# A change to a kernel

A Trainium2 kernel in raw Bass. Each change is traced through the code before it is run; then its result is given, and at the end why.

## The inputs

From the reference program:

~~~python
kernel_name = 'mk_gnn_preln_d4_gnn_r32_32d014'
~~~

The reference program's inputs, by name, type and shape:

~~~text
x: float32 [3125, 128]
src: int32 [50000]
dst: int32 [50000]
edge_type_474: int32 [50000]
edge_weight1: float32 [50000, 1]
L0_gnn_q_w0: float32 [128, 128]
L0_gnn_q_b0: float32 [128]
L0_gnn_k_w0: float32 [128, 128]
L0_gnn_k_b0: float32 [128]
L0_gnn_v_w0: float32 [128, 128]
L0_gnn_v_b0: float32 [128]
L0_gnn_s_w0: float32 [128, 128]
L0_gnn_s_b0: float32 [128]
L0_gnn_q_w1: float32 [128, 128]
L0_gnn_q_b1: float32 [128]
L0_gnn_k_w1: float32 [128, 128]
L0_gnn_k_b1: float32 [128]
L0_gnn_v_w1: float32 [128, 128]
L0_gnn_v_b1: float32 [128]
L0_gnn_s_w1: float32 [128, 128]
L0_gnn_s_b1: float32 [128]
L1_gnn_W1: float32 [128, 128]
L1_gnn_att_src1: float32 [1, 128]
L1_gnn_att_dst1: float32 [1, 128]
L1_gnn_b1: float32 [128]
L1_gnn_W2: float32 [128, 128]
L1_gnn_att_src2: float32 [1, 128]
L1_gnn_att_dst2: float32 [1, 128]
L1_gnn_b2: float32 [128]
L2_gnn_W_qkv: float32 [384, 128]
L2_gnn_W_out: float32 [128, 128]
L3_gnn_rel_emb: float32 [475, 128]
L3_gnn_w_edge: float32 [128, 128]
L3_gnn_w_node: float32 [128, 128]
L3_gnn_w_comp: float32 [128, 128]
~~~

## The kernel

This version passes the check below. Parts that the changes do not touch are left out, as marked.

~~~python
import concourse.bass as bass
from concourse import mybir
from contextlib import ExitStack
N, D, E = 3125, 128, 50000
P = 128
NTL = -(-N // P)
# ... lines 7 to 21 stand in the diff
    ("gat", 1, 128, 132, True, "dst"),
    ("gat", 1, 128, 132, True, "dst"),
# ... lines 24 to 26 left out
def done(count):
    return count + 1 + CR
def build(nc, a, out):
    f32, bf16, i32 = mybir.dt.float32, mybir.dt.bfloat16, mybir.dt.int32
    ALU = mybir.AluOpType
    ACT = mybir.ActivationFunctionType
    X = mybir.AxisListType.X
    rec_dram = {k: nc.dram_tensor(f"rec_{k}", (P * TILES, 4), i32).ap() for k in ("dst", "src")}
    table = [nc.dram_tensor(f"table_{n}", (NPAD, l[3]), f32).ap() for n, l in enumerate(LAYERS)]
    with ExitStack() as ctx:
        def sb(name, shape, dt=f32, c=ctx):
            return c.enter_context(nc.sbuf_tensor(name, shape, dt))
        def sem(name):
            return ctx.enter_context(nc.semaphore(name))
        ident = sb("ident", [P, P])
        ident_bf = sb("ident_bf", [P, P], bf16)
        big_ident = sb("big_ident", [P, P], bf16)
        iota_row = sb("iota_row", [P, P])
# ... lines 45 to 51 stand in the diff
        s_chain = sem("s_chain")
        s_npb = sem("s_npb")
# ... lines 54 to 59 left out
        with ExitStack() as part:
            def sp_(name, shape, dt=f32):
                return sb(name, shape, dt, part)
# ... lines 63 to 73 stand in the diff
            offs = sp_("offs", [EP, NTL])
            tc_i = sp_("tc_i", [P, NTL], i32)
            tc_f = sp_("tc_f", [P, NTL])
            te_f = sp_("te_f", [P, NTL])
            pos_f = sp_("pos_f", [EP, EC])
            pos_i = sp_("pos_i", [EP, EC], i32)
            lo_i = sp_("lo_i", [EP, EC], i32)
# ... lines 81 to 87 stand in the diff
            st_rec = sp_("st_rec", [EP, 2, SB, 4], i32)
            ps_before = part.enter_context(nc.psum_tensor("ps_before", [P, NTL], f32))
            ps_total = part.enter_context(nc.psum_tensor("ps_total", [P, NTL], f32))
# ... lines 91 to 93 left out
            def _(sp):
# ... lines 95 to 101 left out
                sp.wait_ge(s_scat[1], 2 * (EC // (2 * SB)) * SB * 16)
# ... lines 103 to 106 left out
            def _(pool):
                nc.gpsimd.iota(iota_row[:], [[1, P]], base=0, channel_multiplier=0,
# ... lines 109 to 115 stand in the diff
                pool.wait_ge(s_const, 5)
                nc.gpsimd.memset(fill[:, :, 1:2], 2 * P).then_inc(s_const, 1)
                nc.gpsimd.affine_select(out=ident[:], in_=ones_row[:], compare_op=ALU.is_equal, fill=0.0, base=0,
                                        pattern=[[-1, P]], channel_multiplier=1).then_inc(s_const, 1)
                nc.gpsimd.affine_select(out=before[:], in_=ones_row[:], compare_op=ALU.is_gt, fill=0.0, base=0,
                                        pattern=[[1, P]], channel_multiplier=-1).then_inc(s_const, 1)
                pool.wait_ge(s_fill, 32)
                for q, k in enumerate(("dst", "src")):
                    pool.wait_ge(s_pos, q + 1)
                    half = EC // (2 * SB)
                    def scatter(m, h, reused):
                        if reused:
                            pool.wait_ge(s_scat[h], m * (SB * 16) + q * half * SB * 16)
                        cols = bass.ds(m * (2 * SB) + h * SB, SB)
# ... lines 130 to 133 left out
                        for c in range(SB):
                            nc.gpsimd.indirect_dma_start(
                                out=rec_dram[k][:, :],
                                out_offset=bass.IndirectOffsetOnAxis(ap=st_idx[:, h, c:c + 1], axis=0),
# ... lines 138 to 144 left out
            def _(pe):
# ... lines 146 to 150 left out
            def _(dve):
                count = [0]
                def link(ins):
                    count[0] += 1
                    ins.then_inc(s_chain, 1)
                    dve.wait_ge(s_chain, count[0])
# ... lines 157 to 162 left out
                for q, k in enumerate(("dst", "src")):
                    key, other = keys[:, col[k], :], keys[:, 1 - col[k], :]
# ... lines 165 to 174 left out
                    link(nc.vector.tensor_tensor_scan(cum[:].rearrange("p b c -> p (b c)"), flat_hot, flat_hot,
                                                      0.0, ALU.add, ALU.max))
                    link(nc.vector.tensor_copy(last[:, 1:NTL + 1], cum[:, :, EC - 1]))
# ... lines 178 to 190 stand in the diff
                    link(nc.vector.tensor_tensor(cum[:], cum[:], offs[:].unsqueeze(2).broadcast_to([EP, NTL, EC]),
                                                 ALU.add))
# ... lines 193 to 195 left out
                    link(nc.vector.tensor_scalar(lo_i[:], pos_i[:], P - 1, None, ALU.bitwise_and))
                    link(nc.vector.tensor_scalar(hi_i[:], pos_i[:], 7, None, ALU.logical_shift_right))
# ... lines 198 to 205 stand in the diff
                dve.wait_ge(s_rec, 32)
                for k in ("dst", "src"):
                    link(nc.vector.tensor_copy(local[k][:], rec[k][:, :, 1]))
        HEAD = {n: l[1] for n, l in enumerate(LAYERS)}
        WMAX = 3 * (P + 1)
        XN = sb("XN", [P, NTL, D])
        HN = sb("HN", [P, NTL, D])
        QN = sb("QN", [P, NTL, D])
        SK = sb("SK", [P, NTL, D + 4])
        ARENA = sb("ARENA", [P, NTL * 136 + NTL * 256])
        MX = sb("MX", [P, NTL, 8])
# ... lines 217 to 226 left out
        HS = sb("HS", [P, 2, 3, P])
        HT = sb("HT", [P, 2, 3, P])
        idx = sb("idx", [P, UN, BT], i32)
# ... lines 230 to 238 stand in the diff
        ST = sb("ST", [96, 2, P], bf16)
# ... lines 240 to 257 stand in the diff
        ps_pj = psum[4:6]
        names = ("idx_ready rel_ready gather_issued oh_ready ohtps_ready oht_ready nm_ready qe_ready prod_ready pair_ready "
                 "s_ready hi_ready rem_ready s3_ready stps_ready st_ready sb_ready sb_read mt_ready ca_ready "
                 "m_ready me_ready dif_ready sub_ready a_ready co_ready wv_ready ct_ready scaled acc_ready ur_ready").split()
        S = {n: sem(n) for n in names}
        gathered = [sem(f"gathered{k}") for k in range(UN)]
# ... lines 264 to 277 left out
        s_end = sem("s_end")
# ... lines 279 to 313 stand in the diff
            n_in = 0
# ... lines 315 to 328 left out
            for l, (kind, _, _, width, _, _) in enumerate(LAYERS):
                sp.wait_ge(s_tw, l + 1)
                src = {"conv": KV, "qkv": KV, "gat": SK[:], "kg": HN[:]}[kind]
# ... lines 332 to 339 left out
        def _(pool):
# ... lines 341 to 353 left out
            def h_tile(t):
                return HN[:, bass.ds(t, 1), :]
# ... lines 356 to 382 stand in the diff
        def _(act):
# ... lines 384 to 386 left out
            def evacuate_ht(j, par, parts=1):
                act.wait_ge(s_htps, j + 3)
                act.wait_ge(s_pj, j + 1)
                nc.scalar.activation(HT[:, par, 0:parts, :],
                                     ps_ht[par][:, 0:parts * P].rearrange("p (a b) -> p a b", a=parts),
                                     ACT.Copy).then_inc(s_ht, 1)
            def node_tiles(base, parts=1):
# ... lines 394 to 396 left out
                evacuate_ht(base + NTL - 1, 0, parts)
# ... lines 398 to 435 stand in the diff
            node_tiles(NTL)
# ... lines 437 to 462 left out
            nc.scalar.activation(PR[:, 0, 0:3, :], ps_pj[0][:, 0:3 * P].rearrange("p (a b) -> p a b", a=3),
# ... lines 464 to 470 stand in the diff
                for i in range(parts):
                    last = nc.tensor.transpose(ps_ht[par][:, i * P:(i + 1) * P], HS[:, par, i, :], ident[:])
                last.then_inc(s_htps, 1)
                pe.wait_ge(s_ht, j + 3)
                pe.wait_ge(s_pjr, j + 1)
                for i in range(parts):
                    last = nc.tensor.matmul(ps_pj[par][:, i * P:i * P + width], HT[:, par, i, :], w(i),
                                            start=True, stop=True)
                last.then_inc(s_pj, 1)
            def node_tiles(base, w, parts, width):
# ... lines 481 to 483 left out
                node_tile(base + NTL - 1, 0, w, parts, width)
# ... lines 485 to 496 stand in the diff
                    for t in range(BT):
                        last = nc.tensor.transpose(ps_oht[:, t * P:(t + 1) * P], OH[:, k, t, :], ident[:])
# ... lines 499 to 569 stand in the diff
                softmax_layer(q)
            node_tiles(5 * NTL, lambda i: WOUT[:], 1, D)
            softmax_layer(5)
# ... lines 573 to 579 stand in the diff
                ins.then_inc(s_node, 1)
                dve.wait_ge(s_node, count[0])
# ... lines 582 to 607 left out
            def normalised_heads(l, guard_add):
# ... lines 609 to 625 left out
                else:
                    for i in range(h):
                        link(nc.vector.tensor_tensor(s[:, :, i, 0:c], s[:, :, i, 0:c], over(NW[:, :, i]), ALU.mult))
# ... lines 629 to 649 stand in the diff
                        nc.vector.tensor_tensor(PR[:, 0], qe, g[:, :, 0:D], ALU.mult).then_inc(S["prod_ready"], 1)
                        dve.wait_ge(S["prod_ready"], done(gb(l) + n))
                        nc.vector.tensor_reduce(SC[:, par, :, :].rearrange("p t h -> p (t h)"),
                                                PR[:, 0].rearrange("p t (h c) -> p (t h) c", h=h),
                                                X, ALU.add).then_inc(S["s_ready"], 1)
                    elif kind == "gat":
                        nc.vector.tensor_tensor(PR[:, 0, :, 0:1], qe[:, :, 0:1], g[:, :, D:D + 1],
                                                ALU.add).then_inc(S["prod_ready"], 1)
                        dve.wait_ge(S["prod_ready"], done(gb(l) + n))
                        nc.vector.scalar_tensor_tensor(s, PR[:, 0, :, 0:1], 0.2, PR[:, 0, :, 0:1],
                                                       ALU.mult, ALU.max).then_inc(S["s_ready"], 1)
                    else:
                        nc.vector.tensor_tensor(PR[:, 0], qe, g[:, :, D:2 * D], ALU.mult)
                        nc.vector.tensor_tensor(PR[:, 1], qe, g[:, :, 0:D], ALU.mult).then_inc(S["prod_ready"], 1)
                        dve.wait_ge(S["prod_ready"], done(gb(l) + n))
                        nc.vector.tensor_reduce(SC[:, par, :, 0], PR[:, 0], X, ALU.add)
                        nc.vector.tensor_reduce(SC[:, par, :, 1], PR[:, 1], X, ALU.add).then_inc(S["pair_ready"], 1)
# ... lines 667 to 672 stand in the diff
                        r = SR[:, par, 0:BT * h].rearrange("p (t h) -> p t h", h=h)
                        nc.vector.tensor_copy(s3[:, :, 0:h], s).then_inc(S["hi_ready"], 1)
                        dve.wait_ge(S["hi_ready"], done(mb(l) + n))
                        nc.vector.tensor_tensor(r, s, s3[:, :, 0:h], ALU.subtract).then_inc(S["rem_ready"], 1)
                        dve.wait_ge(S["rem_ready"], done(2 * (mb(l) + n)))
                        nc.vector.tensor_copy(s3[:, :, h:2 * h], r).then_inc(S["rem_ready"], 1)
                        dve.wait_ge(S["rem_ready"], done(2 * (mb(l) + n) + 1))
                        nc.vector.tensor_tensor(s3[:, :, 2 * h:3 * h], r, s3[:, :, h:2 * h],
                                                ALU.subtract).then_inc(S["s3_ready"], 1)
# ... lines 682 to 722 stand in the diff
                                wv[:, t, :, c:c + 1].broadcast_to([P, h, c]), ALU.mult)
                    elif h == 1:
# ... lines 725 to 779 stand in the diff
                link(nc.vector.memset(MX[:], -BIG))
            for s in S.values():
                dve.sem_inc(s, CR)
            dve.sem_inc(s_ht, 2)
            dve.sem_inc(s_htps, 2)
            dve.sem_inc(s_pj, 2)
            dve.sem_inc(s_pjr, 2)
# ... lines 787 to 884 left out
        for kind in ("W4", "B4"):
# ... lines 886 to 900 left out
~~~

## The check

Each version is built for the chip and then run in the instruction-level simulator with its race detector on. The run must end, and the outputs must be finite and agree with the reference within bounds. A version can fail by a data race, a semaphore race, a deadlock, NaN or inf, wrong values, a read of memory that it has not written, or a refusal by the build. The simulator fills memory that was never written with NaN and refuses most reads of bytes that still belong to an earlier tile.

## Change 1, to the kernel above

~~~diff
--- before.py
+++ after.py
@@ -7,15 +7,18 @@
 TAIL = N - (NTL - 1) * P
 NPAD = NTL * P
 EP, EC = 125, 400
-TILES = 416
 BT = 4
-NB = TILES // BT
+SLOTS = BT * P
+NB = (E + NTL * (SLOTS - 1)) // SLOTS
+TILES = NB * BT
 UN = 4
+LOOPS = (NB - 3) // UN
 BIG = float(2.0 ** 100)
 TINY = 1e-30
 CR = 8
 NREL = 475
-assert EP * EC == E and TILES % (BT * UN) == 0 and TILES >= (E + NTL * (P - 1)) // P
+SHIFT = SLOTS.bit_length() - 1
+assert EP * EC == E and SLOTS == 1 << SHIFT and NB - 1 - LOOPS * UN >= 2
 LAYERS = [
     ("conv", 8, 16, 256, True, "dst"),
     ("conv", 8, 16, 256, True, "dst"),
@@ -45,7 +48,7 @@
         ones_row = sb("ones_row", [P, P])
         rec = {k: sb(f"rec_sb_{k}", [P, TILES, 4], i32) for k in ("dst", "src")}
         local = {k: sb(f"local_{k}", [P, TILES]) for k in ("dst", "src")}
-        gid = {k: sb(f"gid_{k}", [P, TILES], i32) for k in ("dst", "src")}
+        gid = {k: sb(f"gid_{k}", [P, NB], i32) for k in ("dst", "src")}
         s_const = sem("s_const")
         s_load = sem("s_load")
         s_fill = sem("s_fill")
@@ -63,11 +66,11 @@
             keys = sp_("keys", [EP, 3, EC], i32)
             cum = sp_("cum", [EP, NTL, EC])
             hot = sp_("hot", [EP, NTL, EC])
-            cmp = sp_("cmp", [P, TILES, NTL])
+            cmp = sp_("cmp", [P, NB, NTL])
             bin_i = sp_("bin_i", [EP, EC], i32)
             bin_f = sp_("bin_f", [EP, EC])
             iota_bin = sp_("iota_bin", [P, NTL])
-            iota_tile = sp_("iota_tile", [P, TILES])
+            iota_batch = sp_("iota_batch", [P, NB])
             before = sp_("before", [P, P])
             last = sp_("last", [EP, NTL + 1])
             n_bin = sp_("n_bin", [EP, NTL])
@@ -81,7 +84,7 @@
             hi_i = sp_("hi_i", [EP, EC], i32)
             addr = {k: sp_(f"addr_{k}", [EP, EC], i32) for k in ("dst", "src")}
             recs = {k: sp_(f"recs_{k}", [EP, EC, 4], i32) for k in ("dst", "src")}
-            gid_f = sp_("gid_f", [P, TILES])
+            gid_f = sp_("gid_f", [P, NB])
             fill = sp_("fill", [P, TILES, 4], i32)
             SB = 8
             st_idx = sp_("st_idx", [EP, 2, SB], i32)
@@ -109,7 +112,7 @@
                                allow_small_or_imprecise_dtypes=True).then_inc(s_const, 1)
                 nc.gpsimd.iota(iota_bin[:], [[1, NTL]], base=0, channel_multiplier=0,
                                allow_small_or_imprecise_dtypes=True).then_inc(s_const, 1)
-                nc.gpsimd.iota(iota_tile[:], [[1, TILES]], base=0, channel_multiplier=0,
+                nc.gpsimd.iota(iota_batch[:], [[1, NB]], base=0, channel_multiplier=0,
                                allow_small_or_imprecise_dtypes=True).then_inc(s_const, 1)
                 nc.gpsimd.memset(ones_row[:], 1.0).then_inc(s_const, 1)
                 nc.gpsimd.memset(fill[:], 0).then_inc(s_const, 1)
@@ -178,13 +181,13 @@
                     nc.vector.tensor_tensor(n_bin[:], last[:, 1:NTL + 1], last[:, 0:NTL],
                                             ALU.subtract).then_inc(s_npb, 1)
                     dve.wait_ge(s_cnt, q + 1)
-                    link(nc.vector.tensor_scalar(tc_f[:], ps_total[:], float(P - 1), None, ALU.add))
+                    link(nc.vector.tensor_scalar(tc_f[:], ps_total[:], float(SLOTS - 1), None, ALU.add))
                     link(nc.vector.tensor_copy(tc_i[:], tc_f[:]))
-                    link(nc.vector.tensor_scalar(tc_i[:], tc_i[:], 7, None, ALU.logical_shift_right))
+                    link(nc.vector.tensor_scalar(tc_i[:], tc_i[:], SHIFT, None, ALU.logical_shift_right))
                     link(nc.vector.tensor_copy(tc_f[:], tc_i[:]))
                     link(nc.vector.tensor_tensor_scan(te_f[:], tc_f[:], tc_f[:], 0.0, ALU.add, ALU.max))
                     link(nc.vector.tensor_tensor(tc_f[:], te_f[:], tc_f[:], ALU.subtract))
-                    link(nc.vector.scalar_tensor_tensor(offs[:], tc_f[0:EP], float(P), ps_before[0:EP, :],
+                    link(nc.vector.scalar_tensor_tensor(offs[:], tc_f[0:EP], float(SLOTS), ps_before[0:EP, :],
                                                         ALU.mult, ALU.add))
                     link(nc.vector.tensor_tensor(offs[:], offs[:], last[:, 0:NTL], ALU.subtract))
                     link(nc.vector.tensor_scalar(offs[:], offs[:], -1.0, None, ALU.add))
@@ -198,8 +201,8 @@
                     nc.vector.scalar_tensor_tensor(addr[k][:], lo_i[:], float(TILES), hi_i[:],
                                                    ALU.mult, ALU.add).then_inc(s_pos, 1)
                     link(nc.vector.tensor_tensor(
-                        cmp[:], iota_tile[:].unsqueeze(2).broadcast_to([P, TILES, NTL]),
-                        te_f[:].unsqueeze(1).broadcast_to([P, TILES, NTL]), ALU.is_ge))
+                        cmp[:], iota_batch[:].unsqueeze(2).broadcast_to([P, NB, NTL]),
+                        te_f[:].unsqueeze(1).broadcast_to([P, NB, NTL]), ALU.is_ge))
                     link(nc.vector.tensor_reduce(gid_f[:], cmp[:], X, ALU.add))
                     link(nc.vector.tensor_scalar(gid_f[:], gid_f[:], float(NTL - 1), None, ALU.min))
                     link(nc.vector.tensor_copy(gid[k][:], gid_f[:]))
@@ -230,9 +233,10 @@
         idx_rel = sb("idx_rel", [P, UN, BT], i32)
         gat_buf = sb("gat_buf", [P, UN, BT, 256])
         OH = sb("OH", [P, UN, BT, P])
-        OHT = sb("OHT", [P, 2, BT, P])
-        NM = sb("NM", [P, 2, BT, P], bf16)
+        OHT = sb("OHT", [P, UN, BT, P])
+        NM = sb("NM", [P, UN, BT, P], bf16)
         PR = sb("PR", [P, 2, BT, D])
+        UR = sb("UR", [P, BT, D])
         SC = sb("SC", [P, 2, BT, 8])
         SR = sb("SR", [P, 2, BT * 8])
         S3 = sb("S3", [P, 2, BT * 24], bf16)
@@ -240,18 +244,17 @@
         SEL = {h: sb(f"SEL{h}", [BT * 3 * h, BT, h, P], bf16) for h in (8, 3, 1)}
         RT = {h: sb(f"RT{h}", [BT * 3 * h, BT, h]) for h in (8, 3, 1)}
         RE = {h: sb(f"RE{h}", [BT * 3 * h, 3, BT, h]) for h in (8, 3, 1)}
-        MS = sb("MS", [P, BT, 8])
-        MT = sb("MT", [P, 2, BT, 8])
-        CA = sb("CA", [P, 2, BT, 8])
-        CO = sb("CO", [P, 2, BT, 8])
+        MS = sb("MS", [P, 2, 8])
+        MT = sb("MT", [P, 2, 8])
+        CA = sb("CA", [P, 2, 8])
+        CO = sb("CO", [P, 2, 8])
         SU = sb("SU", [P, 2, BT, 8])
-        WV = sb("WV", [P, 2, BT, WMAX])
+        WV = sb("WV", [P, 2, BT * WMAX])
         SUMR = sb("SUMR", [P, 2, D])
         psum = [ctx.enter_context(nc.psum_tensor(f"bank{n}", [P, 512], f32)) for n in range(8)]
         ps_qe = psum[0:2]
         ps_oht = psum[2]
         ps_me = psum[3]
-        ps_st = psum[3]
         ps_sb = psum[4:6]
         ps_ct = psum[6:8]
         ps_ht = psum[0:2]
@@ -279,35 +282,41 @@
         s_th = sem("s_th")
         s_out = sem("s_out")
         block = ctx.enter_context(nc.Block())
+        def weights_of(l, par):
+            h, c = LAYERS[l][1], LAYERS[l][2]
+            return WV[:, par, 0:BT * h * (c + 1)].rearrange("p (t h c) -> p t h c", t=BT, h=h)
         def acc(l):
             h, c = LAYERS[l][1], LAYERS[l][2]
             return ARENA[:, 0:NTL * h * (c + 1)].rearrange("p (t h c) -> p t h c", t=NTL, h=h)
         KV = ARENA[:, NTL * 136:NTL * 136 + NTL * 256].rearrange("p (t c) -> p t c", t=NTL)
+        def ps_st(k):
+            return ps_ct[(k + 1) % 2][:, 448:512].bitcast(bf16)
         def gb(l):
             return l * NB
         def mb(l):
             return sum(NB for x in LAYERS[:l] if x[4])
-        def halves(l):
-            return 2 if LAYERS[l][1] == 8 else 1
         def sbb(l):
-            return sum(TILES * halves(i) for i in range(l) if LAYERS[i][4])
+            return sum(NB * x[1] for x in LAYERS[:l] if x[4])
         def gathers(l):
             return 2 if LAYERS[l][0] == "kg" else 1
-        def gbase(l):
-            return sum(gathers(i) for i in range(l)) * (NB // UN) * BT * 16
-        def arrived(l, q):
-            return gbase(l) + (q + 1) * (gathers(l) * BT * 16)
+        def arrived(l, q, k):
+            before = sum(gathers(i) for i in range(l)) * len(range(k, NB, UN)) * BT * 16
+            return before + (q + 1) * (gathers(l) * BT * 16)
+        def following(n, q, k, by):
+            return n + by, (q + (k + by) // UN if q is not None else None), (k + by) % UN
         def steps(eng, body):
-            with eng.Fori(0, (NB - UN) // UN) as m:
+            with eng.Fori(0, LOOPS) as m:
                 for j in range(UN):
-                    n = m * UN + (j + 1)
-                    body(n, m + (j + 1) // UN, (j + 1) % UN)
-            for n in range(NB - UN + 1, NB):
+                    body(m * UN + (j + 1), m + (j + 1) // UN, (j + 1) % UN)
+            for n in range(LOOPS * UN + 1, NB):
                 body(n, n // UN, n % UN)
+        def exists(n, by):
+            return by <= NB - 1 - LOOPS * UN if not isinstance(n, int) else 0 <= n + by < NB
         def cols(n):
             return bass.ds(n * BT, BT)
         def groups(eng, regs, l, n):
-            eng.load(regs, gid[LAYERS[l][5]][0:1, cols(n)])
+            at_ = bass.ds(n, len(regs))
+            eng.load(regs, gid[LAYERS[l][5]][0:1, at_])
             return [eng.snap(r, min_val=0, max_val=NTL - 1) for r in regs]
         @block.sync
         def _(sp):
@@ -356,27 +365,30 @@
             for l, (kind, _, _, width, _, key) in enumerate(LAYERS):
                 node_tiles(l, h_tile, 1)
                 pool.wait_ge(s_td, 16 * (l + 1))
+                def gather(n, k):
+                    pool.wait_ge(S["wv_ready"], done(gb(l) + n - UN))
+                    nc.gpsimd.tensor_copy(idx[:, k, :], rec[key][:, cols(n), 0]).then_inc(S["idx_ready"], 1)
+                    if kind == "kg":
+                        nc.gpsimd.tensor_copy(idx_rel[:, k, :], rec[key][:, cols(n), 2]).then_inc(S["rel_ready"], 1)
+                        pool.wait_ge(S["rel_ready"], done(n))
+                        pool.sem_inc(S["gather_issued"], 1)
+                    pool.wait_ge(S["idx_ready"], done(gb(l) + n))
+                    pool.sem_inc(S["gather_issued"], 1)
+                    for t in range(BT):
+                        nc.gpsimd.indirect_dma_start(
+                            out=gat_buf[:, k, t, 0:width], out_offset=None, in_=table[l][:, :],
+                            in_offset=bass.IndirectOffsetOnAxis(ap=idx[:, k, t:t + 1], axis=0),
+                        ).then_inc(gathered[k], 16)
+                        if kind == "kg":
+                            nc.gpsimd.indirect_dma_start(
+                                out=gat_buf[:, k, t, D:2 * D], out_offset=None, in_=a["L3_gnn_rel_emb"][:, :],
+                                in_offset=bass.IndirectOffsetOnAxis(ap=idx_rel[:, k, t:t + 1], axis=0),
+                            ).then_inc(gathered[k], 16)
                 with pool.Fori(0, NB // UN) as m:
                     for k in range(UN):
-                        n = m * UN + k
-                        pool.wait_ge(S["wv_ready"], done(gb(l) + n - UN))
-                        nc.gpsimd.tensor_copy(idx[:, k, :], rec[key][:, cols(n), 0]).then_inc(S["idx_ready"], 1)
-                        if kind == "kg":
-                            nc.gpsimd.tensor_copy(idx_rel[:, k, :], rec[key][:, cols(n), 2]).then_inc(S["rel_ready"], 1)
-                            pool.wait_ge(S["rel_ready"], done(n))
-                            pool.sem_inc(S["gather_issued"], 1)
-                        pool.wait_ge(S["idx_ready"], done(gb(l) + n))
-                        pool.sem_inc(S["gather_issued"], 1)
-                        for t in range(BT):
-                            nc.gpsimd.indirect_dma_start(
-                                out=gat_buf[:, k, t, 0:width], out_offset=None, in_=table[l][:, :],
-                                in_offset=bass.IndirectOffsetOnAxis(ap=idx[:, k, t:t + 1], axis=0),
-                            ).then_inc(gathered[k], 16)
-                            if kind == "kg":
-                                nc.gpsimd.indirect_dma_start(
-                                    out=gat_buf[:, k, t, D:2 * D], out_offset=None, in_=a["L3_gnn_rel_emb"][:, :],
-                                    in_offset=bass.IndirectOffsetOnAxis(ap=idx_rel[:, k, t:t + 1], axis=0),
-                                ).then_inc(gathered[k], 16)
+                        gather(m * UN + k, k)
+                for n in range(NB // UN * UN, NB):
+                    gather(n, n % UN)
             a5 = acc(5)
             node_tiles(6, lambda t: a5[:, bass.ds(t, 1), :, 0:D].rearrange("p a h d -> p (a h) d"), 3)
         @block.scalar
@@ -398,38 +410,39 @@
             def softmax_layer(l):
                 kind, h, c, width, has_max, key = LAYERS[l]
                 def transposed_onehots(n, q, k):
-                    par = k % 2
                     act.wait_ge(S["ohtps_ready"], done(gb(l) + n))
                     if has_max:
-                        act.wait_ge(S["me_ready"], done(mb(l) + n - 2))
-                    act.wait_ge(S["qe_ready"], done(gb(l) + n - 2))
+                        act.wait_ge(S["me_ready"], done(mb(l) + n - UN))
+                    act.wait_ge(S["qe_ready"], done(gb(l) + n - UN))
                     v = ps_oht[:].rearrange("p (t e) -> p t e", t=BT)
-                    nc.scalar.activation(OHT[:, par], v, ACT.Copy).then_inc(S["oht_ready"], 1)
-                    nc.scalar.activation(NM[:, par], v, ACT.Copy, bias=-1.0).then_inc(S["nm_ready"], 1)
+                    nc.scalar.activation(OHT[:, k], v, ACT.Copy).then_inc(S["oht_ready"], 1)
+                    nc.scalar.activation(NM[:, k], v, ACT.Copy, bias=-1.0).then_inc(S["nm_ready"], 1)
                 def scores_transposed(n, q, k):
-                    if not has_max:
-                        return
                     rows = BT * 3 * h
                     act.wait_ge(S["stps_ready"], done(mb(l) + n))
                     nc.scalar.activation(ST[0:rows, k % 2, :],
-                                         ps_st[0:rows, 128:192].bitcast(bf16), ACT.Copy).then_inc(S["st_ready"], 1)
+                                         ps_st(k)[0:rows, :], ACT.Copy).then_inc(S["st_ready"], 1)
                 def exponentials(n, q, k):
                     par = k % 2
+                    act.wait_ge(S["ct_ready"], done(gb(l) + n - 2))
+                    if has_max:
+                        act.wait_ge(S["ca_ready"], done(mb(l) + n))
+                        nc.scalar.activation(CO[:, par, 0:h], CA[:, par, 0:h], ACT.Exp).then_inc(S["co_ready"], 1)
                     act.wait_ge(S["sub_ready"], done(gb(l) + n))
-                    act.wait_ge(S["ct_ready"], done((gb(l) + n - 1) * BT - 1))
-                    if has_max:
-                        act.wait_ge(S["ca_ready"], done((mb(l) + n + 1) * BT - 1))
-                        nc.scalar.activation(CO[:, par, :, 0:h], CA[:, par, :, 0:h], ACT.Exp).then_inc(S["co_ready"], 1)
-                    w = WV[:, par, :, 0:h * (c + 1)].rearrange("p t (h c) -> p t h c", h=h)
-                    nc.scalar.activation(w[:, :, :, c], SU[:, par, :, 0:h], ACT.Exp).then_inc(S["a_ready"], 1)
-                def step(n, q, k, more=True):
-                    scores_transposed(n, q, k)
-                    if more:
-                        transposed_onehots(n + 1, q + (k + 1) // UN, (k + 1) % UN)
+                    nc.scalar.activation(weights_of(l, par)[:, :, :, c], SU[:, par, :, 0:h],
+                                         ACT.Exp).then_inc(S["a_ready"], 1)
+                def step(n, q, k):
+                    if has_max and exists(n, 1):
+                        scores_transposed(*following(n, q, k, 1))
+                    if exists(n, 2):
+                        transposed_onehots(*following(n, q, k, 2))
                     exponentials(n, q, k)
                 transposed_onehots(0, 0, 0)
+                transposed_onehots(1, 0, 1)
+                if has_max:
+                    scores_transposed(0, 0, 0)
                 step(0, 0, 0)
-                steps(act, lambda n, q, k: step(n, q, k, not (isinstance(n, int) and n == NB - 1)))
+                steps(act, step)
             node_sqrt(0)
             node_tiles(0)
             softmax_layer(0)
@@ -464,7 +477,7 @@
                                  ACT.Tanh).then_inc(s_th, 1)
         @block.tensor
         def _(pe):
-            regs = [pe.alloc_register(f"pe_group{t}") for t in range(BT)]
+            regs = [pe.alloc_register("pe_group")]
             def node_tile(j, par, w, parts, width):
                 pe.wait_ge(s_hs, j + 1)
                 pe.wait_ge(s_ht, j + 1)
@@ -485,12 +498,8 @@
             def softmax_layer(l):
                 kind, h, c, width, has_max, key = LAYERS[l]
                 w = h * (c + 1)
-                slots = 4 if w <= 256 else 2
-                per_bank = slots // 2
                 expand = {"conv": QN, "qkv": QN, "gat": AD, "kg": HN}[kind]
                 ew = 1 if kind == "gat" else D
-                nh = halves(l)
-                hp = h // nh
                 def onehots_transposed(n, q, k):
                     pe.wait_ge(S["oh_ready"], done(gb(l) + n))
                     pe.wait_ge(S["nm_ready"], done(gb(l) + n - 1))
@@ -499,71 +508,71 @@
                     last.then_inc(S["ohtps_ready"], 1)
                 def expansion(n, q, k):
                     par = k % 2
-                    gs = groups(pe, regs, l, n)
+                    g, = groups(pe, regs, l, n)
                     pe.wait_ge(S["oht_ready"], done(gb(l) + n))
                     pe.wait_ge(S["prod_ready"], done(gb(l) + n - 2))
                     for t in range(BT):
-                        last = nc.tensor.matmul(ps_qe[par][:, t * P:t * P + ew], OHT[:, par, t, :],
-                                                expand[:, bass.ds(gs[t], 1), :].rearrange("p a d -> p (a d)"),
+                        last = nc.tensor.matmul(ps_qe[par][:, t * P:t * P + ew], OHT[:, k, t, :],
+                                                expand[:, bass.ds(g, 1), :].rearrange("p a d -> p (a d)"),
                                                 start=True, stop=True)
                     last.then_inc(S["qe_ready"], 1)
                 def parts_transposed(n, q, k):
-                    if has_max:
-                        pe.wait_ge(S["s3_ready"], done(mb(l) + n))
-                        nc.tensor.transpose(ps_st[0:96, 128:192].bitcast(bf16), S3[:, k % 2, :],
-                                            ident_bf[:]).then_inc(S["stps_ready"], 1)
-                def masked_scores(n, q, k):
-                    if not has_max:
-                        return
-                    par, rows = k % 2, BT * 3 * h
-                    pe.wait_ge(S["st_ready"], done(mb(l) + n))
-                    pe.wait_ge(S["nm_ready"], done(gb(l) + n))
+                    pe.wait_ge(S["s3_ready"], done(mb(l) + n))
+                    nc.tensor.transpose(ps_st(k)[0:96, :], S3[:, k % 2, :],
+                                        ident_bf[:]).then_inc(S["stps_ready"], 1)
+                def masked_scores(n, k, heads):
+                    rows = BT * 3 * h
+                    if 0 in heads:
+                        pe.wait_ge(S["st_ready"], done(mb(l) + n))
+                        pe.wait_ge(S["nm_ready"], done(gb(l) + n))
+                    for i in heads:
+                        pe.wait_ge(S["sb_read"], done(sbb(l) + n * h + i - 2))
+                        bank = ps_sb[(n * h + i) % 2 if isinstance(n, int) else (k * h + i) % 2]
+                        nc.tensor.matmul(bank[:], big_ident[:], NM[:, k].rearrange("p t e -> p (t e)"),
+                                         start=True, stop=False)
+                        for t in range(BT):
+                            last = nc.tensor.matmul(bank[:, t * P:(t + 1) * P], SEL[h][0:rows, t, i, :],
+                                                    ST[0:rows, k % 2, :], start=False, stop=(t == BT - 1))
+                        last.then_inc(S["sb_ready"], 1)
+                def maxima_expanded(n, q, k):
+                    par = k % 2
+                    pe.wait_ge(S["mt_ready"], done(mb(l) + n))
                     for t in range(BT):
-                        for g in range(nh):
-                            u = t * nh + g
-                            pe.wait_ge(S["sb_read"], done(sbb(l) + n * (BT * nh) + u - 2))
-                            bank = ps_sb[u % 2]
-                            nc.tensor.matmul(bank[:, 0:hp * P], big_ident[:],
-                                             NM[:, par, t, :].unsqueeze(1).broadcast_to([P, hp, P]),
-                                             start=True, stop=False)
-                            for i in range(hp):
-                                last = nc.tensor.matmul(bank[:, i * P:(i + 1) * P], SEL[h][0:rows, t, g * hp + i, :],
-                                                        ST[0:rows, par, :], start=False, stop=(i == hp - 1))
-                            last.then_inc(S["sb_ready"], 1)
-                def maxima_expanded(n, q, k):
-                    if has_max:
-                        par = k % 2
-                        pe.wait_ge(S["mt_ready"], done((mb(l) + n + 1) * BT - 1))
-                        for t in range(BT):
-                            last = nc.tensor.matmul(ps_me[:, par * 32 + t * 8:par * 32 + t * 8 + h],
-                                                    OHT[:, par, t, :], MT[:, par, t, 0:h], start=True, stop=True)
-                        last.then_inc(S["me_ready"], 1)
-                def sums(n, q, k):
+                        last = nc.tensor.matmul(ps_me[:, t * 8:t * 8 + h], OHT[:, k, t, :], MT[:, par, 0:h],
+                                                start=True, stop=True)
+                    last.then_inc(S["me_ready"], 1)
+                def sums(n, k):
                     par = k % 2
                     pe.wait_ge(S["wv_ready"], done(gb(l) + n))
+                    pe.wait_ge(S["acc_ready"], done(gb(l) + n - 2))
                     for t in range(BT):
-                        if t % per_bank == 0:
-                            pe.wait_ge(S["acc_ready"], done((gb(l) + n) * BT + t + per_bank - 1 - slots))
-                        s = t % slots
-                        dst = ps_ct[s // 2][:, (s % 2) * 256:(s % 2) * 256 + w] if slots == 4 else ps_ct[s][:, 0:w]
-                        nc.tensor.matmul(dst, OH[:, k, t, :], WV[:, par, t, 0:w],
-                                         start=True, stop=True).then_inc(S["ct_ready"], 1)
-                def step(n, q, k, more=True):
-                    parts_transposed(n, q, k)
-                    if more:
-                        onehots_transposed(n + 1, q + (k + 1) // UN, (k + 1) % UN)
-                    masked_scores(n, q, k)
-                    if not (isinstance(n, int) and n == 0):
-                        sums(n - 1, None, (k - 1) % UN)
-                    maxima_expanded(n, q, k)
-                    if more:
-                        expansion(n + 1, q + (k + 1) // UN, (k + 1) % UN)
+                        last = nc.tensor.matmul(ps_ct[par][:, 0:w], OH[:, k, t, :], WV[:, par, t * w:(t + 1) * w],
+                                                start=(t == 0), stop=(t == BT - 1))
+                    last.then_inc(S["ct_ready"], 1)
+                def step(n, q, k):
+                    if has_max:
+                        masked_scores(n, k, range(0, min(h, 2)))
+                        if exists(n, 1):
+                            parts_transposed(*following(n, q, k, 1))
+                    if exists(n, -1):
+                        sums(n - 1, (k - 1) % UN)
+                    if exists(n, 2):
+                        onehots_transposed(*following(n, q, k, 2))
+                    if has_max:
+                        masked_scores(n, k, range(2, h))
+                        maxima_expanded(n, q, k)
+                    if exists(n, 2):
+                        expansion(*following(n, q, k, 2))
                 onehots_transposed(0, 0, 0)
+                onehots_transposed(1, 0, 1)
                 pe.wait_ge(s_start, l + 1)
                 expansion(0, 0, 0)
+                expansion(1, 0, 1)
+                if has_max:
+                    parts_transposed(0, 0, 0)
                 step(0, 0, 0)
-                steps(pe, lambda n, q, k: step(n, q, k, not (isinstance(n, int) and n == NB - 1)))
-                sums(NB - 1, None, (NB - 1) % UN)
+                steps(pe, step)
+                sums(NB - 1, (NB - 1) % UN)
             pe.wait_ge(s_w, N_W)
             for q, (w, width) in enumerate(((W4[0], 512), (W4[1], 512), (WG[0], 128), (WG[1], 128), (WQKV, 384))):
                 node_tiles(q * NTL, lambda i, w=w, width=width: w[:, 0:width], 1, width)
@@ -573,7 +582,7 @@
             node_tiles(6 * NTL, lambda i: WKG[:, i, :], 3, P)
         @block.vector
         def _(dve):
-            regs = [dve.alloc_register(f"dve_group{t}") for t in range(BT)]
+            regs = [dve.alloc_register(f"dve_group{t}") for t in range(2)]
             count = [0]
             def link(ins):
                 count[0] += 1
@@ -629,21 +638,21 @@
             def softmax_layer(l):
                 kind, h, c, width, has_max, key = LAYERS[l]
                 w = h * (c + 1)
-                slots = 4 if w <= 256 else 2
-                per_bank = slots // 2
-                nh = halves(l)
-                hp = h // nh
                 sums = acc(l)
-                def onehots(n, q, k):
+                def onehots(n, k):
                     nc.vector.tensor_tensor(
                         OH[:, k], iota_row[:].unsqueeze(1).broadcast_to([P, BT, P]),
                         local[key][:, cols(n)].unsqueeze(2).broadcast_to([P, BT, P]),
                         ALU.is_equal).then_inc(S["oh_ready"], 1)
-                def scores(n, q, k):
+                def scores(n, q, k, meanwhile):
                     par = k % 2
                     s = SC[:, par, :, 0:h]
+                    todo = list(meanwhile)
+                    def other():
+                        if todo:
+                            todo.pop(0)()
                     dve.wait_ge(S["qe_ready"], done(gb(l) + n))
-                    dve.wait_ge(gathered[k], arrived(l, q))
+                    dve.wait_ge(gathered[k], arrived(l, q, k))
                     qe = ps_qe[par][:].rearrange("p (t d) -> p t d", t=BT)
                     g = gat_buf[:, k]
                     if kind in ("conv", "qkv"):
@@ -667,6 +676,7 @@
                         dve.wait_ge(S["pair_ready"], done(n))
                         nc.vector.tensor_tensor(SC[:, par, :, 2], SC[:, par, :, 0], SC[:, par, :, 1],
                                                 ALU.add).then_inc(S["s_ready"], 1)
+                    other()
                     dve.wait_ge(S["s_ready"], done(gb(l) + n))
                     if has_max:
                         s3 = S3[:, par, 0:BT * 3 * h].rearrange("p (t r) -> p t r", t=BT)
@@ -682,41 +692,42 @@
                     else:
                         nc.vector.tensor_scalar(SU[:, par, :, 0:h], s, -10.0, 10.0, ALU.max,
                                                 ALU.min).then_inc(S["sub_ready"], 1)
-                def maxima(n, q, k, gs):
+                    while todo:
+                        other()
+                def maxima(n, k, group):
                     par = k % 2
-                    for t in range(BT):
-                        tile_ = (mb(l) + n) * BT + t
-                        for g in range(nh):
-                            u = t * nh + g
-                            dve.wait_ge(S["sb_ready"], done(sbb(l) + n * (BT * nh) + u))
-                            nc.vector.tensor_reduce(
-                                MS[:, t, g * hp:(g + 1) * hp],
-                                ps_sb[u % 2][:, 0:hp * P].rearrange("p (h e) -> p h e", h=hp),
-                                X, ALU.max).then_inc(S["sb_read"], 1)
-                        m_old = MX[:, bass.ds(gs[t], 1), 0:h].rearrange("p a h -> p (a h)")
-                        dve.wait_ge(S["sb_read"], done(sbb(l) + n * (BT * nh) + t * nh + nh - 1))
-                        dve.wait_ge(S["m_ready"], done(tile_ - 1))
-                        nc.vector.tensor_tensor(MT[:, par, t, 0:h], m_old, MS[:, t, 0:h],
-                                                ALU.max).then_inc(S["mt_ready"], 1)
-                        dve.wait_ge(S["mt_ready"], done(tile_))
-                        nc.vector.tensor_tensor(CA[:, par, t, 0:h], m_old, MT[:, par, t, 0:h],
-                                                ALU.subtract).then_inc(S["ca_ready"], 1)
-                        dve.wait_ge(S["ca_ready"], done(tile_))
-                        nc.vector.tensor_tensor(m_old, MT[:, par, t, 0:h], MS[:, t, 0:h], ALU.max).then_inc(S["m_ready"], 1)
-                def below_maximum(n, q, k):
+                    for i in range(h):
+                        dve.wait_ge(S["sb_ready"], done(sbb(l) + n * h + i))
+                        bank = ps_sb[(n * h + i) % 2 if isinstance(n, int) else (k * h + i) % 2]
+                        nc.vector.tensor_reduce(MS[:, par, i:i + 1], bank[:], X, ALU.max).then_inc(S["sb_read"], 1)
+                    m_old = MX[:, bass.ds(group, 1), 0:h].rearrange("p a h -> p (a h)")
+                    dve.wait_ge(S["sb_read"], done(sbb(l) + (n + 1) * h - 1))
+                    dve.wait_ge(S["m_ready"], done(mb(l) + n - 1))
+                    nc.vector.tensor_tensor(MT[:, par, 0:h], m_old, MS[:, par, 0:h], ALU.max).then_inc(S["mt_ready"], 1)
+                    dve.wait_ge(S["mt_ready"], done(mb(l) + n))
+                    nc.vector.tensor_tensor(CA[:, par, 0:h], m_old, MT[:, par, 0:h],
+                                            ALU.subtract).then_inc(S["ca_ready"], 1)
+                def keep_maxima(n, k, group):
+                    par = k % 2
+                    m_old = MX[:, bass.ds(group, 1), 0:h].rearrange("p a h -> p (a h)")
+                    dve.wait_ge(S["ca_ready"], done(mb(l) + n))
+                    nc.vector.tensor_tensor(m_old, MT[:, par, 0:h], MS[:, par, 0:h], ALU.max).then_inc(S["m_ready"], 1)
+                def below_maximum(n, k, meanwhile):
                     par = k % 2
                     su = SU[:, par, :, 0:h]
-                    me = ps_me[:, par * 32:(par + 1) * 32].rearrange("p (t h) -> p t h", t=BT)[:, :, 0:h]
+                    me = ps_me[:, 0:32].rearrange("p (t h) -> p t h", t=BT)[:, :, 0:h]
                     dve.wait_ge(S["me_ready"], done(mb(l) + n))
                     nc.vector.tensor_tensor(su, SC[:, par, :, 0:h], me, ALU.subtract).then_inc(S["dif_ready"], 1)
+                    meanwhile()
                     dve.wait_ge(S["dif_ready"], done(mb(l) + n))
                     nc.vector.tensor_scalar(su, su, 0.0, None, ALU.min).then_inc(S["sub_ready"], 1)
                 def weighted(n, k):
                     par = k % 2
                     dve.wait_ge(S["a_ready"], done(gb(l) + n))
                     g = gat_buf[:, k]
-                    wv = WV[:, par, :, 0:w].rearrange("p t (h c) -> p t h c", h=h)
+                    wv = weights_of(l, par)
                     if h == 8:
+                        flat = wv.rearrange("p t h c -> p (t h) c")
                         for t in range(BT):
                             last = nc.vector.tensor_tensor(
                                 wv[:, t, :, 0:c], g[:, t, D:2 * D].rearrange("p (h c) -> p h c", h=h),
@@ -725,55 +736,75 @@
                         last = nc.vector.tensor_tensor(wv[:, :, 0, 0:c], g[:, :, 0:D],
                                                        wv[:, :, 0, c:c + 1].broadcast_to([P, BT, c]), ALU.mult)
                     else:
-                        nc.vector.tensor_tensor(PR[:, 0], g[:, :, 0:D], g[:, :, D:2 * D],
+                        nc.vector.tensor_tensor(UR[:], g[:, :, 0:D], g[:, :, D:2 * D],
                                                 ALU.add).then_inc(S["ur_ready"], 1)
-                        dve.wait_ge(S["ur_ready"], done(n))
-                        for i, rows in enumerate((g[:, :, D:2 * D], g[:, :, 0:D], PR[:, 0])):
+                        for i, rows in enumerate((g[:, :, D:2 * D], g[:, :, 0:D], UR[:])):
+                            if i == 2:
+                                dve.wait_ge(S["ur_ready"], done(n))
                             last = nc.vector.tensor_tensor(wv[:, :, i, 0:c], rows,
                                                            wv[:, :, i, c:c + 1].broadcast_to([P, BT, c]), ALU.mult)
                     last.then_inc(S["wv_ready"], 1)
-                def add_up(n, k, gs):
+                def rescale(n, k, group):
+                    if has_max and h == 8:
+                        total = sums[:, bass.ds(group, 1)].rearrange("p a h c -> p (a h) c")
+                        dve.wait_ge(S["acc_ready"], done(gb(l) + n - 1))
+                        dve.wait_ge(S["co_ready"], done(mb(l) + n))
+                        nc.vector.tensor_tensor(total, total,
+                                                CO[:, k % 2, :].unsqueeze(2).broadcast_to([P, h, c + 1]),
+                                                ALU.mult).then_inc(S["scaled"], 1)
+                def add_up(n, k, group):
                     par = k % 2
-                    for t in range(BT):
-                        tile_ = (gb(l) + n) * BT + t
-                        s = t % slots
-                        ct = ps_ct[s // 2][:, (s % 2) * 256:(s % 2) * 256 + w] if slots == 4 else ps_ct[s][:, 0:w]
-                        total = sums[:, bass.ds(gs[t], 1)].rearrange("p a h c -> p (a h) c")
-                        dve.wait_ge(S["acc_ready"], done(tile_ - 1))
+                    total = sums[:, bass.ds(group, 1)].rearrange("p a h c -> p (a h) c")
+                    ct = ps_ct[par][:, 0:w].rearrange("p (h c) -> p h c", h=h)
+                    dve.wait_ge(S["acc_ready"], done(gb(l) + n - 1))
+                    dve.wait_ge(S["ct_ready"], done(gb(l) + n))
+                    if h == 8:
                         if has_max:
-                            dve.wait_ge(S["co_ready"], done(mb(l) + n))
-                        if has_max and h == 8:
-                            nc.vector.tensor_tensor(total, total, CO[:, par, t, :].unsqueeze(2).broadcast_to([P, h, c + 1]),
-                                                    ALU.mult).then_inc(S["scaled"], 1)
-                            dve.wait_ge(S["scaled"], done(tile_))
-                        dve.wait_ge(S["ct_ready"], done(tile_ + per_bank - 1 - t % per_bank))
-                        ctv = ct.rearrange("p (h c) -> p h c", h=h)
-                        if h == 8:
-                            last = nc.vector.tensor_tensor(total, total, ctv, ALU.add)
-                        else:
-                            for i in range(h):
-                                last = nc.vector.scalar_tensor_tensor(total[:, i, :], total[:, i, :],
-                                                                      CO[:, par, t, i:i + 1], ctv[:, i, :],
-                                                                      ALU.mult, ALU.add)
-                        last.then_inc(S["acc_ready"], 1)
-                def step(n, q, k, more=True, previous=True):
-                    scores(n, q, k)
-                    if more:
-                        onehots(n + 1, None, (k + 1) % UN)
-                    if previous:
-                        weighted(n - 1, (k - 1) % UN)
+                            dve.wait_ge(S["scaled"], done(gb(l) + n))
+                        last = nc.vector.tensor_tensor(total, total, ct, ALU.add)
+                    else:
+                        dve.wait_ge(S["co_ready"], done(mb(l) + n))
+                        for i in range(h):
+                            last = nc.vector.scalar_tensor_tensor(total[:, i, :], total[:, i, :],
+                                                                  CO[:, par, i:i + 1], ct[:, i, :],
+                                                                  ALU.mult, ALU.add)
+                    last.then_inc(S["acc_ready"], 1)
+                def step(n, q, k):
+                    now = before = None
+                    if exists(n, -1):
+                        before, now = groups(dve, regs, l, n - 1)
+                    else:
+                        now, _ = groups(dve, regs, l, n)
+                    others = []
+                    if exists(n, 2):
+                        others.append(lambda: onehots(n + 2, (k + 2) % UN))
+                    if exists(n, -1):
+                        others.append(lambda: weighted(n - 1, (k - 1) % UN))
+                    if exists(n, 1):
+                        scores(*following(n, q, k, 1), others)
+                    else:
+                        for other in others:
+                            other()
                     if has_max:
-                        maxima(n, q, k, groups(dve, regs, l, n))
-                    if previous:
-                        add_up(n - 1, (k - 1) % UN, groups(dve, regs, l, n - 1))
+                        maxima(n, k, now)
+                    if exists(n, -1):
+                        rescale(n - 1, (k - 1) % UN, before)
                     if has_max:
-                        below_maximum(n, q, k)
-                onehots(0, 0, 0)
-                step(0, 0, 0, previous=False)
-                steps(dve, lambda n, q, k: step(n, q, k, not (isinstance(n, int) and n == NB - 1)))
-                weighted(NB - 1, (NB - 1) % UN)
-                add_up(NB - 1, (NB - 1) % UN, groups(dve, regs, l, NB - 1))
-                dve.wait_ge(S["acc_ready"], done(gb(l + 1) * BT - 1))
+                        keep_maxima(n, k, now)
+                        below_maximum(n, k, lambda: add_up(n - 1, (k - 1) % UN, before) if exists(n, -1) else None)
+                    elif exists(n, -1):
+                        add_up(n - 1, (k - 1) % UN, before)
+                onehots(0, 0)
+                onehots(1, 1)
+                scores(0, 0, 0, [])
+                step(0, 0, 0)
+                steps(dve, step)
+                k = (NB - 1) % UN
+                weighted(NB - 1, k)
+                _, g = groups(dve, regs, l, NB - 2)
+                rescale(NB - 1, k, g)
+                add_up(NB - 1, k, g)
+                dve.wait_ge(S["acc_ready"], done(gb(l + 1) - 1))
                 dve.sem_inc(s_end, 1)
             def clear(l):
                 link(nc.vector.memset(acc(l), 0.0))
~~~

### Trace

1. Hunks in order.
- Constants: `NB`, `TILES`, `LOOPS`, `SLOTS`, `SHIFT`. Batches now belong to one node group.
- `gid`, `cmp`, `iota_batch`, `gid_f`: sized by `NB`.
- Binning: 511 added, shift by `SHIFT`, offsets times 512.
- SBUF: `OHT` and `NM` get `UN` slots, `UR` is new, `MS/MT/CA/CO` are per batch, `WV` is flat.
- PSUM: `ps_st(k)` moves from bank 3 into columns 448:512 of `ps_ct`; `ps_me` is single.
- Helpers: `arrived`, `following`, `exists`, `steps`, `groups`.
- Pool: `gather` gets a tail after its loop.
- ACT: one-hots run two batches ahead and score transposes one ahead.
- PE: one head per 512-column bank, `sums` accumulates four tiles, reordered step.
- DVE: `scores` one batch ahead with interleaved `others`; new `rescale`, `keep_maxima`.

2. Constants. NTL = 25, so NB = (50000 + 25·511)//512 = 62775//512 = 122. TILES = 488, LOOPS = 119//4 = 29, and the loop covers n = 1..116, the tail 117..121. The assert has 122−1−116 = 5 ≥ 2. Inside the loop `exists(n, 2)` is true, since the largest n+2 is 118. The sum of ceil(e/512) cannot exceed 122, so every edge has a place; positions stay below 62464.

3. Space. Growth: `rec` +2304, `local` +576, `gid` −2352, `OHT` +4096, `NM` +2048, `UR` +2048, small buffers −640, about 8 KB. The total cannot be formed, because lines 217 to 226 are left out. In the scoped part `cmp` falls from 41600 to 12200 bytes.

4. Gathers. Pool's loop covers n = 0..119 and the tail 120, 121. Slots 0 and 1 get 31 batches per layer, 2 and 3 get 30. `len(range(k, NB, UN))` gives 31, 31, 30, 30, so the base agrees.

5. Is slot reuse broken at a layer edge, as 122 is not a multiple of 4? For n = 0 the wait names the earlier layer's batch 118, while slot 0 was last used by 120. Pool first passes `pool.wait_ge(s_td, 16 * (l + 1))`, behind the new node features, which need the finished sums (`acc_ready` to `gb(l+1)-1`, then `s_end`). The printed part of that chain supports the ordering. ACT's `OHT` writes likewise follow the new layer's one-hots, made on DVE after that final wait.

6. `ps_st` in `ps_ct`. Batch n+1 is transposed in PE step n into bank n%2. That bank's earlier sums, of n−2, are read by `add_up(n-2)` in DVE step n−1, ahead of `s3_ready` of n+1 in DVE step n; the DVE queue is FIFO. ACT's read ends before `st_ready` of n+1, which PE waits for in step n+1 before `sums(n)` writes bank n%2. Columns: the widest sum is 3·129 = 387, below 448. `start=(t == 0)` and its three followers are adjacent on PE, so no other group clears their bits.

7. Masked scores. For h = 8, heads 0 and 1 use banks 0 and 1; head 2 waits `sb_read` of head 0. The parity `k*h+i` equals that of `n*h+i`, as n and k differ by a multiple of 4. Across layers 122·h is even. The 512-column output is exactly one bank, within the Trainium skill's PSUM page's limit of one bank per matmul.

8. `ps_me` with one buffer: `maxima_expanded(n+1)` waits `mt_ready` of n+1, which DVE issues after `below_maximum(n)`. Closed by that wait.

9. OH slots: `onehots(n + 2)` overwrites slot (n−2)%4. `add_up(n-2)` in DVE step n−1 waited `ct_ready` of n−2. For n = 2, batch 4 takes slot 0 after `ct_ready` of 0. Closed.

10. Semaphore counts. `ct_ready`, `acc_ready`, `mt_ready`, `ca_ready`, `m_ready` and `co_ready` each rise once per batch and are awaited at `gb+n` or `mb+n`. `scaled` is used with gb(l)+n; layers 0 and 1, both conv, raise it contiguously from zero. Final loads: `groups(…, NB - 2)` reads 120 and 121, inside 122.

11. Deadlock, max layer, n = 5. PE step 5 needs `s3_ready` of 6 (DVE step 5, from `qe_ready` of 6, PE step 4), then `wv_ready` of 4 (DVE step 5, from `a_ready` of 4, ACT step 4), then `oh_ready` of 7 (DVE step 5). DVE's `maxima(5)` needs heads 2 to 7, issued after those. No cycle appears.

12. SU, max branch: `below_maximum(n)` writes slot n%2, last read by ACT for n−2. `weighted(n-2)` in DVE step n−1 waited `a_ready` of n−2. Ordered.

13. SU, branch without a maximum. `nc.vector.tensor_scalar(SU[:, par, :, 0:h], s, -10.0, 10.0, ALU.max, ...)` sits in `scores`, now called for n+1 in DVE step n. It overwrites slot (n+1)%2, the slot of n−1. ACT reads that in `exponentials(n-1)`, signalled by `a_ready` of n−1. Does DVE wait for it first? `others` is `[onehots(n+2), weighted(n-1)]`; the single `other()` before the write pops `onehots`. `weighted(n-1)`, which holds the `a_ready` wait, runs only in `while todo:` after the write.

14. Numbers, n = 5: `scores(6)` writes SU[0]; ACT reads SU[0] in `exponentials(4)`. Could another wait order them? DVE holds `qe_ready` of 6, from PE step 4, which needs `oht_ready` of 6, from ACT step 4. There `transposed_onehots` of 6 comes before `exponentials(4)`, so it proves nothing of the later read. `gathered` of 6 needs `wv_ready` of 2. DVE step 4 passed `a_ready` of 3 and `ct_ready` of 3. None follows ACT's read of batch 4. The write and the read are unordered. The before version wrote SU for n in step n, after `weighted(n-2)` in step n−1, so moving `scores` ahead lost the order.

15. Is such a layer present? Lines 24 to 26 are left out. The printed code tests `has_max and h == 8`, and the other arm of `add_up` waits on `co_ready` unconditionally, so a layer without a maximum must have h = 8. The printed conv and gat entries have a maximum; qkv is the remaining h = 8 kind. The clip branch is then live, very probably in qkv.

16. Remaining: `WV` is guarded by `ct_ready` of n−2; `CO` by `ca_ready` of n, behind `add_up(n-2)`; `ST` by `stps_ready`, after `masked_scores(n-1)` on PE.

17. Weighing. The one fault found is the SU overwrite against ACT's exponential in the layer without a maximum. In time ACT may well finish first, so values could be right, yet nothing orders the two. A data race report is the forecast; the doubt lies in the hidden layer entry and the detector's reach.

Verdict before the run: it fails with a data race (chance of passing: 25 in 100).

### Result

The version failed with a data race.

~~~text
RaceCondition: Single-core race (core 0)
WRITE(SU) without proper synchronization with prior op READ(SU) which is Activation instruction #2575, but this WRITE is only synchronized with Activation instructions through #2573.
Prior Instruction I-2629 : ACT Activation wait:S[sub_ready]>=497 out=[dt.float32@WV_set+16:[[3096, 128], [17, 32]]] in=[dt.float32@SU_set:[[64, 128], [1, 32]], 0, 1, 0] func=ActivationFunctionType.Exp  update:S[a_ready]++1
Current Instruction I-10630 : DVE TensorScalarPtr wait:S[s_ready]>=R[DVE_tmp_10607] out=[dt.float32@SU_set:[[64, 128], [1, 32]]] in=[dt.float32@SC_set:[[64, 128], [1, 32]], -10, 10] op0=AluOpType.max reverse0=False op1=AluOpType.min reverse1=False apply_transpose=False is_tensor_scalar_addr=False is_scalar_tensor_tensor=False is_tensor_tensor_scan=False negate_second_output=False  update:S[sub_ready]++1
~~~

## Trying a fix

Steps 13 and 14 found it: `SU_set` offset 0 is slot 0; `sub_ready` >= 497 is `done(488)`, batch 0 of layer 4, read by Activation #2575. The DVE clip is ordered only through #2573. It must first wait for `a_ready` two batches back.

~~~diff
--- before.py
+++ after.py
@@ -691,4 +691,5 @@
                                                 ALU.subtract).then_inc(S["s3_ready"], 1)
                     else:
+                        dve.wait_ge(S["a_ready"], done(gb(l) + n - 2))
                         nc.vector.tensor_scalar(SU[:, par, :, 0:h], s, -10.0, 10.0, ALU.max,
                                                 ALU.min).then_inc(S["sub_ready"], 1)
~~~

The wait puts ACT's read of the slot before the clip that reuses it. ACT reaches `exponentials(n-2)` with `sub_ready` of n-2 and `ct_ready` of n-4, neither of which depends on the clip of n, so no cycle forms. For n = 0 in layer 0 the target is 7, below the initial 8. No count or space changes. The rest of layer 4 and the following layer had not run to the end, so a hidden second fault is the main risk. Chance of passing: 86 in 100.

The patched version passed the check.

The run bears out that the clip needed the `a_ready` wait and that no cycle forms; the patched version was not run on a chip. The patch cures the fault by waiting for the very read that has to end. In that branch the clip can no longer overlap ACT's exponential of two batches back. More slots in `SU` (not run) would be another place to mend, and popping `weighted(n - 1)` first another. The try's target of 7 for layer 0 never arises, because the clip runs only in layer 4. There the target for n = 0 is `done(486)` = 495, and `a_ready` stands at 496 once layer 3 is done.

## Why change 1 failed

A slot may be overwritten only after a wait that follows its last read on the other engine. The Trainium skill's overview supplies the rule: engines run in parallel, and unsynced concurrent access to the same memory is a real hazard. Before the change, `weighted` of the batch two back had waited for `a_ready` a step earlier. A chip could read the later batch's scores; timing may hide it (not run).

The trace in hindsight. The forecast was right, and steps 13 and 14 decided it. Step 16 names the right semaphore for `ST` but the wrong order behind it: `stps_ready` of n is raised in PE step n−1 after at most the first two heads of `masked_scores(n-1)`. What frees that ST slot is `masked_scores(n-2)`, finished in PE step n−2, so the conclusion holds.

Step 14 traced batches 4 and 6; the message names the read of batch 0, the same pattern at the layer's start. Step 15 rested partly on left-out lines. The result settles it: the layer is number 4, at the `WQKV` place in the node-tile list, and the clip does run there. Step 17's doubt about the detector's reach is settled too. Step 3's total and the hidden part of step 5's chain stay unseen, though the patched version shows that neither fails the check.

To carry over. When a stage is moved one batch ahead over a two-slot buffer, find for each branch the wait that proves the other engine's last read of that slot, and check that it still stands before the write, also where callbacks are popped in an order.
